# A change to a kernel

A Trainium2 kernel in raw Bass. Each change is traced through the code before it is run; then its result is given, and at the end why.

## The inputs

The reference program's inputs, by name, type and shape:

~~~text
x: float32 [8, 512, 256]
ctx_1024: float32 [8, 1601, 256]
L0_attn_past_kv: float32 [16, 16, 16]
L0_attn_W_qkv: float32 [256, 768]
L0_attn_gn_weight: float32 [16]
L0_attn_gn_bias: float32 [16]
L0_xattn_Wq: float32 [256, 256]
L0_xattn_bq: float32 [256]
L0_xattn_Wk: float32 [256, 256]
L0_xattn_bk: float32 [256]
L0_xattn_Wv: float32 [256, 256]
L0_xattn_bv: float32 [256]
L0_xattn_Wo: float32 [256, 256]
L0_xattn_bo: float32 [256]
L0_ffn_gate_w: float32 [8, 256]
L0_ffn_lb_bias: float32 [8]
L0_ffn_expert_gate_w: float32 [8, 128, 256]
L0_ffn_expert_up_w: float32 [8, 128, 256]
L0_ffn_expert_down_w: float32 [8, 256, 128]
L0_ffn_shared_gate_w: float32 [256, 256]
L0_ffn_shared_up_w: float32 [256, 256]
L0_ffn_shared_down_w: float32 [256, 256]
~~~

## The kernel

This version passes the check below. Parts that the changes do not touch are left out, as marked.

~~~python
from contextlib import ExitStack
import numpy as np
import concourse.bass as bass
from concourse import mybir
F32 = mybir.dt.float32
BF16 = mybir.dt.bfloat16
F32R = mybir.dt.float32r
ALU = mybir.AluOpType
ACT = mybir.ActivationFunctionType
AX = mybir.AxisListType
P = 128
B, T, D, H = 8, 512, 256, 16
HD = D // H
TT = T // P
KT = D // P
HT = P // HD
NT = B * TT
S = 1601
SC = -(-S // P)
EPS = 1e-5
def widths(total, step):
    return [min(step, total - i) for i in range(0, total, step)]
R_BANKS = 6
SPLIT_PASSES = ((1, 0), (0, 1), (0, 0))
Y_BANKS = (7, 6)
R_ITEMS = 36
R_LINKS = 19
def retention(nc, x_all, ln2, io):
    with ExitStack() as ctx:
        def sb(name, shape, dt=F32):
            return ctx.enter_context(nc.sbuf_tensor(name, shape, dt))
        def sem(name):
            return ctx.enter_context(nc.semaphore(name))
        ps = ctx.enter_context(nc.psum_tensor("r_ps", [P, 8, 512], F32))
# ... lines 35 to 75 left out
        filled, drained = sem("r_filled"), sem("r_drained")
# ... lines 77 to 85 left out
        NCONST = 10
        block = ctx.enter_context(nc.Block())
        @block.sync
        def _(sp):
            sp.dma_start(x_all[:, 0:TT, :], io["x"][0].rearrange("(n p) d -> p n d", p=P)).then_inc(x_loaded, 16)
            sp.dma_start(ident[:], io["ident"]).then_inc(ident_loaded, 16)
            sp.dma_start(wqkv[:], io["wqkv"].rearrange("(k p) n -> p k n", p=P)).then_inc(rw_loaded, 16)
            for t, name in ((kscale, "kscale"), (qdecay, "qdecay"), (headmask, "headmask"),
                            (blockmask, "blockmask"), (chunkdecay, "chunkdecay"), (meanw, "meanw"),
                            (decay, "decay"), (past, "past"), (gw, "gw"), (gb, "gb")):
                sp.dma_start(t[:], io[name]).then_inc(consts, 16)
            for b in range(1, B):
                sp.wait_ge(x_loaded, 16 * b)
                sp.dma_start(x_all[:, b * TT:(b + 1) * TT, :],
                             io["x"][b].rearrange("(n p) d -> p n d", p=P)).then_inc(x_loaded, 16)
        @block.tensor
        def _(pe):
            def v_of(c, f):
                return vz[:, c, f * HT // 2:(f + 1) * HT // 2, 0:4:3, :]
            def turn_y(b):
                pe.wait_ge(y_ready, (b + 1) * KT)
                if not (isinstance(b, int) and b == 0):
                    pe.wait_ge(x1_ready, b * 2)
                for half in range(2):
                    for t in range(2):
                        for f in range(KT):
                            m = pe.transpose(ps[:, Y_BANKS[half], t * D + f * P:t * D + (f + 1) * P],
                                             y[:, f, (2 * half + t) * P:(2 * half + t + 1) * P], ident[:])
                    m.then_inc(y_filled, 1)
            def stats(b):
                pe.wait_ge(stats_ready, b + 1)
                pe.matmul(ps[:, R_BANKS, 0:2], meanw[:], rs2[:], start=True, stop=True).then_inc(stats_filled, 1)
            def turn_rows(b, bank):
                pe.wait_ge(xn_ready, b + 1)
                for f in range(KT):
                    o = bank()
                    for t in range(TT):
                        m = pe.transpose(ps[:, o, t * P:(t + 1) * P], xn[:, t, f * P:(f + 1) * P], ident[:])
                    m.then_inc(filled, 1)
            def product(out_, lhs, rhs):
                for n, (l, r) in enumerate(SPLIT_PASSES):
                    for kk in range(KT):
                        m = pe.matmul(out_, lhs(l, kk), rhs(r, kk), start=n == 0 and kk == 0,
                                      stop=n == len(SPLIT_PASSES) - 1 and kk == KT - 1)
                return m
            def batch(b, last=False):
# ... lines 132 to 134 left out
                def bank():
                    if not (first and KT + k[0] < R_BANKS):
                        pe.wait_ge(drained, start + (k[0] - R_BANKS + 1))
                    k[0] += 1
                    return (KT + k[0] - 1) % R_BANKS
                pe.wait_ge(drained, start if first else start - 1)
                for part in range(2):
                    if part and not first:
# ... lines 143 to 156 left out
                def scores(c):
                    for f in range(KT):
                        if c == 0:
                            pe.wait_ge(q_wide, b * KT * HT + (f + 1) * HT)
                        for half in range(2):
                            o = bank()
                            pe.matmul(ps[:, o, :], kT[:, f, c * P:(c + 1) * P],
                                      qwide[:, f, 4 * half:4 * half + 4, c * P:(c + 1) * P],
                                      start=True, stop=True).then_inc(filled, 1)
                def states(c):
                    for f in range(KT):
                        o = bank()
                        pe.matmul(ps[:, o, 0:P], kd[:, c, f * P:(f + 1) * P],
                                  v_of(c, f), start=True, stop=True).then_inc(filled, 1)
                def output(c):
# ... lines 172 to 181 left out
                    for f in range(KT):
                        for odd in range(2):
                            for pair in range(HT // 2):
                                h = f * HT + 2 * pair + odd
                                m = pe.matmul(ps[32 * pair:32 * (pair + 1), o, f * P:(f + 1) * P],
                                              vz[:, c, h // 2, 2 * odd:2 * odd + 2, :].rearrange("p x d -> p (x d)"),
                                              probs[:, c % 2, h, :], start=False,
                                              stop=f == KT - 1 and odd == 1 and pair == HT // 2 - 1,
                                              tile_position=(0, 32 * pair), skip_group_check=True)
                    m.then_inc(filled, 1)
                probs_item = [12, 18, 25, 32]
# ... lines 193 to 218 left out
            def root(n):
                act.wait_ge(var_ready, n)
                nc.scalar.activation(std[:], var[:], ACT.Sqrt).then_inc(std_ready, 1)
            def widen(b, f):
                act.wait_ge(drained, KT + b * R_ITEMS + (f + 1))
                for h in range(HT):
                    ins = nc.scalar.activation(qwide[:, f, h, :], qT[:, f, :], ACT.Copy, scale=headmask[:, h:h + 1])
                    ins.then_inc(q_wide, 1)
# ... lines 227 to 251 left out
            def decay_q(b):
                pool.wait_ge(drained, KT + b * R_ITEMS + KT)
                qd = qdecay[:].unsqueeze(2).broadcast_to([P, KT, TT, P])
                nc.gpsimd.tensor_tensor(qg[:].rearrange("p k (c t) -> p k c t", c=TT),
                                        qT[:].rearrange("p k (c t) -> p k c t", c=TT), qd,
                                        ALU.mult).then_inc(q_decayed, 1)
            def group_norm(b):
                pool.wait_ge(affine_ready, b + 1)
                nc.gpsimd.tensor_tensor(pool_carrier[:], ga[:], gbm[:], ALU.add)
                for f in range(KT):
                    nc.gpsimd.tensor_scalar(y[:, f, :], rT[:, f, :], ga[:, f:f + 1], gbm[:, f:f + 1],
                                            ALU.mult, ALU.add).then_inc(y_ready, 1)
# ... lines 264 to 269 left out
        def _(dve):
            steps = [0]
            base = [0]
            def link(ins):
                steps[0] += 1
                ins.then_inc(link_r, 1)
                dve.wait_ge(link_r, base[0] + steps[0])
            def carry_wait():
                nc.vector.memset(carrier[:], 0.0)
            def row_moments(b):
                for t in range(TT):
                    ins = nc.vector.bn_stats(bst[:, t, :], x_all[:, bass.ds(b * TT + t, 1), :].rearrange("p o d -> p (o d)"))
                link(ins)
                carry_wait()
                for t in range(TT):
                    ins = nc.vector.bn_aggr(lmv[:, t, :], bst[:, t, :])
                link(ins)
                nc.vector.tensor_scalar(var[:], lmv[:, :, 1], EPS, None, ALU.add).then_inc(var_ready, 1)
            def normalise_moments(b):
                dve.wait_ge(x_loaded, b * 16 + 16)
                row_moments(b)
            def normalise(b, n):
                dve.wait_ge(std_ready, n)
                link(nc.vector.reciprocal(rstd[:], std[:]))
                for t in range(TT):
                    ins = nc.vector.tensor_scalar(xn[:, t, :], x_all[:, bass.ds(b * TT + t, 1), :].rearrange("p o d -> p (o d)"),
                                                  lmv[:, t, 0:1], rstd[:, t:t + 1], ALU.subtract, ALU.mult)
                ins.then_inc(xn_ready, 1)
            def second_moments(b):
                for half in range(2):
                    dve.wait_ge(y_filled, b * 2 + (half + 1))
                    xb = x_all[:, bass.ds(b * TT + 2 * half, 2), :]
                    nc.vector.tensor_tensor(xb, xb, ps[:, Y_BANKS[half], :].rearrange("p (t d) -> p t d", t=2),
                                            ALU.add).then_inc(x1_ready, 1)
                dve.wait_ge(x1_ready, b * 2 + 2)
                carry_wait()
                row_moments(b)
            def keep_second(b, n):
                out = ln2[:, bass.ts(b, TT), :]
                nc.vector.tensor_copy(out[:, :, 0], lmv[:, :, 0])
                dve.wait_ge(std_ready, n)
                link(nc.vector.reciprocal(out[:, :, 1], std[:]))
            def batch_moments(items):
                dve.wait_ge(drained, items)
                carry_wait()
                link(nc.vector.bn_aggr(rmv[:], rbst[:]))
                nc.vector.tensor_copy(rs2[:, 0:1], rmv[:, 0:1])
                nc.vector.scalar_tensor_tensor(out=rs2[:, 1:2], in0=rmv[:, 0:1], scalar=rmv[:, 0:1],
                                               in1=rmv[:, 1:2], op0=ALU.mult, op1=ALU.add).then_inc(stats_ready, 1)
            def batch_variance(b):
                dve.wait_ge(stats_filled, b + 1)
                link(nc.vector.tensor_copy(gs2[:], ps[:, R_BANKS, 0:2]))
                link(nc.vector.tensor_scalar(rmv[:, 0:1], gs2[:, 0:1], gs2[:, 0:1], None, ALU.mult))
                link(nc.vector.tensor_scalar(rmv[:, 1:2], gs2[:, 1:2], rmv[:, 0:1], EPS, ALU.subtract, ALU.add))
                nc.vector.tensor_copy(var[:], rmv[:, 1:2].broadcast_to([P, TT])).then_inc(var_ready, 1)
            def batch_affine(n):
                dve.wait_ge(std_ready, n)
                link(nc.vector.reciprocal(rstd[:], std[:]))
                link(nc.vector.tensor_scalar(ga[:], gw[:], rstd[:, 0:1], None, ALU.mult))
                link(nc.vector.tensor_scalar(gbm[:], ga[:], gs2[:, 0:1], None, ALU.mult))
                nc.vector.tensor_tensor(gbm[:], gb[:], gbm[:], ALU.subtract).then_inc(affine_ready, 1)
            def keep_xnT(f, o):
                link(nc.vector.tensor_copy(xnT[0][:, f, :], ps[:, o, :]))
                nc.vector.tensor_tensor(xnT[1][:, f, :], ps[:, o, :], xnT[0][:, f, :],
                                        ALU.subtract).then_inc(drained, 1)
            def batch(b, roots, first=False, last=False):
                k = [0]
                start = KT + b * R_ITEMS
                def item():
                    dve.wait_ge(filled, start + (k[0] + 1))
                    k[0] += 1
                    return (KT + k[0] - 1) % R_BANKS
                if not first:
                    batch_moments(start)
                for dst in (qT, kT):
                    for f in range(KT):
                        nc.vector.tensor_copy(dst[:, f, :], ps[:, item(), :]).then_inc(drained, 1)
                    if dst is qT and not first:
                        batch_variance(b - 1)
                for c in range(TT):
                    o = item()
                    nc.vector.tensor_tensor(kd[:, c, :], ps[:, o, 0:D], kscale[:], ALU.mult)
                    nc.vector.tensor_copy(vz[:, c, :, 0:4:3, :], ps[:, o, D:2 * D].rearrange(
                        "p (h x d) -> p h x d", x=2, d=HD)).then_inc(drained, 1)
                    if c == 1 and not first:
                        batch_affine(roots + 1)
                def scores(c):
                    for f in range(KT):
                        for half in range(2):
                            h = f * HT + half * 4
                            nc.vector.tensor_tensor(probs[:, c % 2, h:h + 4, :],
                                                    ps[:, item(), :].rearrange("p (h t) -> p h t", h=4),
                                                    decay[:, h:h + 4, :], ALU.mult).then_inc(drained, 1)
                def states(c):
                    for f in range(KT):
                        o = item()
                        if c == 0:
                            nc.vector.tensor_tensor(state[:, 1, f, :], ps[:, o, 0:P], blockmask[:],
                                                    ALU.mult).then_inc(drained, 1)
                        else:
                            link(nc.vector.tensor_tensor(stmp[:], ps[:, o, 0:P], blockmask[:], ALU.mult))
                            nc.vector.scalar_tensor_tensor(out=state[:, c + 1, f, :], in0=state[:, c, f, :],
                                                           scalar=chunkdecay[:, f:f + 1], in1=stmp[:],
                                                           op0=ALU.mult, op1=ALU.add).then_inc(drained, 1)
                            dve.wait_ge(drained, start + k[0])
                def output(c):
                    o = item()
                    nc.vector.tensor_copy(rT[:, :, c * P:(c + 1) * P],
                                          ps[:, o, 0:D].rearrange("p (f t) -> p f t", f=KT))
                    nc.vector.bn_stats(rbst[:, c, :], ps[:, o, 0:D]).then_inc(drained, 1)
                scores(0)
                scores(1)
                if not first:
                    second_moments(b - 1)
                states(0)
                output(0)
                if not first:
                    keep_second(b - 1, roots + 2)
                scores(2)
                if not last:
                    normalise_moments(b + 1)
                states(1)
                output(1)
                if not last:
                    normalise(b + 1, roots + (1 if first else 3))
                scores(3)
                states(2)
                output(2)
                if not last:
                    for f in range(KT):
                        keep_xnT(f, item())
                output(3)
                assert k[0] == R_ITEMS - last * KT
            normalise_moments(0)
            normalise(0, 1)
            for f in range(KT):
                dve.wait_ge(filled, f + 1)
                keep_xnT(f, f)
            dve.wait_ge(consts, 16 * NCONST)
            past_h = past[:].unsqueeze(2).broadcast_to([P, KT, HT, HD])
            mask_h = blockmask[:].rearrange("p (h e) -> p h e", h=HT).unsqueeze(1).broadcast_to([P, KT, HT, HD])
            for f in range(KT):
                ins = nc.vector.scalar_tensor_tensor(out=past_bd[:, f, :].rearrange("p (h e) -> p h e", h=HT),
                                                     in0=past_h[:, f], scalar=float(D), in1=mask_h[:, f],
                                                     op0=ALU.mult, op1=ALU.mult)
            ins.then_inc(past_ready, 1)
            dve.wait_ge(vz_zero, 1)
            batch(0, 1, first=True)
            base[0], steps[0] = steps[0], 0
            before = base[0]
            with dve.Fori(1, B - 1) as b:
                base[0] = (b - 1) * R_LINKS + before
                batch(b, 3 * b - 1)
            assert steps[0] == R_LINKS, steps[0]
            base[0], steps[0] = before + (B - 2) * R_LINKS, 0
            batch(B - 1, 3 * B - 4, last=True)
            batch_moments(B * R_ITEMS)
            batch_variance(B - 1)
            batch_affine(3 * B - 1)
            second_moments(B - 1)
            keep_second(B - 1, 3 * B)
G = 4
GH = H // G
KPARTS = [0, 1, 0, 2, 0, 1]
QPARTS = [0, 0, 1, 0, 2, 1]
NB = len(KPARTS)
XR = NB * HD
MR = 3
FULL = S // 512
TAIL = S - FULL * 512
W_BANKS = 3
COLS = [(i * 512, w) for i, w in enumerate(widths(S, 512))]
V_RUNS = [(0, 2), (2, 2), (4, 2), (6, 2), (8, 2), (10, 1), (11, 1), (12, 1)]
SPLITS = KT + KT * len(COLS)
K_CHUNKS = (1, 3, 6, 8)
V_CHUNKS = ((1, 12), (1, 12), (2, 12), (2, 12), (3, 1), (3, 3), (3, 6), (3, 8))
def next_group_items(g):
    out = []
    for j in range(GH):
        out += [("max", g, j, t, i) for t in range(TT) for i in range(FULL)] + [("tails", g, j)]
    return out
def projection_items():
    q = [("xnT", f) for f in range(KT)] + [("q", f) for f in range(KT)]
    k = [("k", f, i) for f in range(KT) for i in range(len(COLS))]
    v = [("v", i) for i in range(len(V_RUNS))]
    return q, k, v
def work_of(prev, following):
    plan = [[[] for _ in range(SC)] for _ in range(G)]
    q, k, v = projection_items()
    if prev:
        plan[0][1].append(("norm", G - 1))
        plan[0][3] += [("oT", 0), ("oT", 1)]
        plan[0][5].append(("wo", 0))
        plan[0][6].append(("wo", 1))
    if following:
        plan[0][7] += q[0:2]
        plan[0][10].append(q[2])
        plan[0][12].append(q[3])
        for n, item in enumerate(k):
            plan[1 + n // len(COLS)][K_CHUNKS[n % len(COLS)]].append(item)
        for item, (g, c) in zip(v, V_CHUNKS):
            plan[g][c].append(item)
    for g in range(1, G):
        plan[g][1].append(("norm", g - 1))
    for g in range(G):
        if g < G - 1 or following:
            todo = next_group_items((g + 1) % G)
            for c in range(SC - 2):
                m = 5 if c < 8 else 4
                plan[g][c] += todo[:m]
                todo = todo[m:]
            assert not todo
            plan[g][SC - 2].append(("shift", (g + 1) % G))
    return plan
def order(plan):
    return [item for group in plan for chunk in group for item in chunk]
def prologue_items():
    q, k, v = projection_items()
    return q + k + v + next_group_items(0) + [("shift", 0)]
N_PRO = len(prologue_items())
N_FIRST = len(order(work_of(False, True)))
N_MID = len(order(work_of(True, True)))
PREV = N_MID - N_FIRST
X_LINKS = 22
S_ITEMS = 2 * SC * G
def cross_attention(nc, x_all, ln2, io):
    assert N_MID % W_BANKS == 0
    with ExitStack() as ctx:
        def sb(name, shape, dt=F32):
            return ctx.enter_context(nc.sbuf_tensor(name, shape, dt))
        def sem(name):
            return ctx.enter_context(nc.semaphore(name))
        ps = ctx.enter_context(nc.psum_tensor("x_ps", [P, 8, 512], F32))
        PV, WORK = 4, 5
        ident = sb("x_ident", [P, P])
        identb = sb("x_identb", [P, P], BF16)
        wq, wk, wv, wo = (sb("x_w" + n, [P, KT, D]) for n in "qkvo")
        bq, bk = sb("x_bq", [P, KT]), sb("x_bk", [P, KT])
        bv, bo = sb("x_bv", [P, D]), sb("x_bo", [P, D])
        kst = [sb(f"x_kst{g}", [XR + MR, GH, S], BF16) for g in range(G)]
        qst = [sb(f"x_qst{g}", [XR + MR, GH, T], BF16) for g in range(G)]
        vst = [sb(f"x_vst{g}", [P, SC, GH, HD + 1]) for g in range(G)]
        v_all = sb("x_v_all", [P, SC, D])
        ctxT = sb("x_ctxT", [P, KT, S])
        kp = sb("x_kp", [P, KT, 3, S], BF16)
        qp = sb("x_qp", [P, KT, 3, T], BF16)
        rest = sb("x_rest", [P, 2, 512])
        left = sb("x_left", [P, 512])
        probs = sb("x_probs", [P, 4, 2, T])
        ou = sb("x_ou", [P, T])
        o_all = sb("x_o_all", [P, TT, D])
        oT = sb("x_oT", [P, KT, T])
        otmp = ou[:].rearrange("p (n d) -> p n d", n=2)
        xn, xnT = o_all, oT
        mx = sb("x_mx", [P, GH, TT, FULL + 1])
        negm = sb("x_negm", [P, GH, TT])
        mres = sb("x_mres", [P, GH, TT])
        mparts = sb("x_mparts", [P, TT, GH, MR], BF16)
        mrows = sb("x_mrows", [GH * MR, T], BF16)
        rden = sb("x_rden", [P, TT, GH])
        k_dram = nc.dram_tensor("k_parts", [B, KT, 3, P, S], BF16, kind="Internal").ap()
        q_dram = nc.dram_tensor("q_parts", [B, KT, 3, P, T], BF16, kind="Internal").ap()
        consts, ctx_loaded, ones_set = sem("x_consts"), sem("ctx_loaded"), sem("ones_set")
        ones_loaded = sem("ones_loaded")
        filled, drained = sem("w_filled"), sem("w_drained")
        s_filled, exp_done, pv_used = sem("s_filled"), sem("exp_done"), sem("pv_used")
        pv_evac = sem("pv_evac")
        xn_ready, mparts_ready, m_loaded = sem("x_xn_ready"), sem("mparts_ready"), sem("m_loaded")
        split_step, split_done = sem("split_step"), sem("split_done")
        q_spilled, k_spilled = sem("q_spilled"), [sem(f"k_spilled{f}") for f in range(KT)]
        v_ready = sem("v_ready")
        kq_loaded = [sem(f"kq_loaded{g}") for g in range(G)]
        link_x = sem("x_link")
        NCONST = 9
        KQ = 16 * 2 * NB
        plans = {"first": work_of(False, True), "mid": work_of(True, True), "last": work_of(True, False)}
        def start_of(b):
            return N_PRO if isinstance(b, int) and b == 0 else b * N_MID + N_PRO - PREV
        def bank_of(b, n):
            return WORK + ((N_PRO if isinstance(b, int) and b == 0 else N_PRO - PREV) + n) % W_BANKS
        def position(kind, item):
            return order(plans[kind]).index(item)
        def split(engine, ops, dst, b1, n, count, w):
            engine.wait_ge(drained, count)
            whole = rest[:, n % 2, 0:w]
            ops.tensor_tensor(dst(1), whole, dst(0), ALU.subtract)
            ops.tensor_tensor(left[:, 0:w], whole, dst(0), ALU.subtract).then_inc(split_step, 1)
            engine.wait_ge(split_step, b1 * SPLITS + (n + 1))
            ops.tensor_tensor(dst(2), left[:, 0:w], dst(1), ALU.subtract).then_inc(split_done, 1)
            engine.wait_ge(split_done, b1 * SPLITS + (n + 1))
        block = ctx.enter_context(nc.Block())
        @block.sync
        def _(sp):
            for t, name in ((ident, "ident"), (bq, "bq"), (bk, "bk"), (bv, "bv"), (bo, "bo")):
                sp.dma_start(t[:], io[name]).then_inc(consts, 16)
            for t, name in ((wq, "wq"), (wk, "wk"), (wv, "wv"), (wo, "wo")):
                sp.dma_start(t[:], io[name].rearrange("(k p) n -> p k n", p=P)).then_inc(consts, 16)
            def load_ctx(b):
                sp.dma_start(ctxT[:], io["ctxT"][b].rearrange("(k p) c -> p k c", p=P)).then_inc(ctx_loaded, 16)
            def spill_q(b):
                sp.wait_ge(split_done, b * SPLITS + KT)
                sp.dma_start(q_dram[b].rearrange("k j p t -> p (k j) t"),
                             qp[:].rearrange("p k j t -> p (k j) t")).then_inc(q_spilled, 16)
            def spill_k(b, f):
                sp.wait_ge(split_done, b * SPLITS + KT + (f + 1) * len(COLS))
                sp.dma_start(k_dram[b, f].rearrange("j p t -> p j t"), kp[:, f]).then_inc(k_spilled[f], 16)
            def load_group(b, g):
                f, lo = g // 2, (g % 2) * GH * HD
                if lo == 0:
                    sp.wait_ge(k_spilled[f], b * 16 + 16)
                    if f == 0:
                        sp.wait_ge(q_spilled, b * 16 + 16)
                for dst, src, parts in ((qst[g], q_dram, QPARTS), (kst[g], k_dram, KPARTS)):
                    for n, part in enumerate(parts):
                        sp.dma_start(dst[n * HD:(n + 1) * HD, :, :],
                                     src[b, f, part, lo:lo + GH * HD, :].rearrange("(j d) c -> d j c", d=HD)
                                     ).then_inc(kq_loaded[g], 16)
            def attended(b, g):
                sp.wait_ge(s_filled, b * S_ITEMS + (g + 1) * 2 * SC)
            def load_shift(b, g, done):
                sp.wait_ge(drained, done)
                for j in range(GH):
                    sp.dma_start(qst[g][XR:XR + MR, j, :], mrows[j * MR:(j + 1) * MR, :]).then_inc(m_loaded, 16)
            for g in range(G):
                sp.dma_start(kst[g][XR:XR + MR, :, :], io["ones_rows"]).then_inc(ones_loaded, 16)
            load_ctx(0)
            spill_q(0)
            for f in range(KT):
                spill_k(0, f)
                load_group(0, 2 * f)
                load_group(0, 2 * f + 1)
            load_shift(0, 0, N_PRO)
            def batch(b, kind):
                start = start_of(b)
                if kind != "last":
                    if kind == "first":
                        sp.wait_ge(drained, N_PRO)
                    else:
                        sp.wait_ge(drained, start - 1)
                    load_ctx(b + 1)
                if kind != "first":
                    attended(b - 1, G - 1)
                    load_group(b, G - 1)
                for g in range(G):
                    if kind != "last":
                        if g == 1:
                            spill_q(b + 1)
                            spill_k(b + 1, 0)
                        if g >= 1:
                            if g > 1:
                                attended(b, g - 1)
                            load_group(b + 1, g - 1)
                        if g == 2:
                            spill_k(b + 1, 1)
                    if g < G - 1 or kind != "last":
                        load_shift(b, (g + 1) % G, start + (position(kind, ("shift", (g + 1) % G)) + 1))
            batch(0, "first")
            with sp.Fori(1, B - 1) as b:
                batch(b, "mid")
            batch(B - 1, "last")
        @block.tensor
        def _(pe):
            pe.wait_ge(consts, 16 * NCONST)
            pe.wait_ge(ones_set, 6)
            pe.wait_ge(ones_loaded, 16 * G)
            def work(item, bank, b, b1, at):
                o = ps[:, bank, :]
                kind = item[0]
                if kind == "xnT":
                    pe.wait_ge(xn_ready, b1 + 1)
                    for t in range(TT):
                        m = pe.transpose(o[:, t * P:(t + 1) * P], xn[:, t, item[1] * P:(item[1] + 1) * P], ident[:])
                elif kind == "q":
                    pe.wait_ge(drained, at(("xnT", 1)))
                    for kk in range(KT):
                        m = pe.matmul(o, wq[:, kk, item[1] * P:(item[1] + 1) * P], xnT[:, kk, :],
                                      start=kk == 0, stop=kk == KT - 1)
                elif kind == "k":
                    pe.wait_ge(ctx_loaded, b1 * 16 + 16)
                    c, w = COLS[item[2]]
                    for kk in range(KT):
                        m = pe.matmul(o[:, 0:w], wk[:, kk, item[1] * P:(item[1] + 1) * P], ctxT[:, kk, c:c + w],
                                      start=kk == 0, stop=kk == KT - 1)
                elif kind == "v":
                    c0, n = V_RUNS[item[1]]
                    for c in range(c0, c0 + n):
                        w = min(P, S - c * P)
                        for kk in range(KT):
                            m = pe.matmul(o[0:w, (c - c0) * D:(c - c0 + 1) * D], ctxT[:, kk, c * P:c * P + w],
                                          wv[:, kk, :], start=kk == 0, stop=kk == KT - 1)
                elif kind == "max":
                    _, g, j, t, i = item
                    m = pe.matmul(o, qst[g][0:XR, j, t * P:(t + 1) * P], kst[g][0:XR, j, i * 512:(i + 1) * 512],
                                  start=True, stop=True)
                elif kind == "tails":
                    _, g, j = item
                    for t in range(TT):
                        m = pe.matmul(o[:, t * TAIL:(t + 1) * TAIL], qst[g][0:XR, j, t * P:(t + 1) * P],
                                      kst[g][0:XR, j, FULL * 512:S], start=True, stop=True)
                elif kind == "shift":
                    for t in range(TT):
                        m = pe.matmul(o[0:GH * MR, t * P:(t + 1) * P], mparts[:, t, :, :], identb[:],
                                      start=True, stop=True)
                elif kind == "norm":
                    for t in range(TT):
                        m = pe.transpose(o[:, t * P:(t + 1) * P], ou[:, t * P:(t + 1) * P], ident[:])
                elif kind == "oT":
                    pe.wait_ge(drained, at(("norm", G - 1)))
                    for t in range(TT):
                        m = pe.transpose(o[:, t * P:(t + 1) * P], o_all[:, t, item[1] * P:(item[1] + 1) * P],
                                         ident[:])
                elif kind == "wo":
                    pe.wait_ge(drained, at(("oT", 1)))
                    for n in range(2):
                        t = 2 * item[1] + n
                        for kk in range(KT):
                            m = pe.matmul(o[:, n * D:(n + 1) * D], oT[:, kk, t * P:(t + 1) * P], wo[:, kk, :],
                                          start=kk == 0, stop=kk == KT - 1)
                m.then_inc(filled, 1)
            for n, item in enumerate(prologue_items()):
                if n >= W_BANKS:
                    pe.wait_ge(drained, n - W_BANKS + 1)
                if item == ("max", 0, 0, 0, 0):
                    pe.wait_ge(kq_loaded[0], KQ)
                if item == ("shift", 0):
                    pe.wait_ge(mparts_ready, 1)
                work(item, WORK + n % W_BANKS, 0, 0, lambda i: prologue_items().index(i) + 1)
            def batch(b, kind):
                start = start_of(b)
                plan = plans[kind]
                k = [0]
                def values(g, q):
                    if q == 0:
                        if not (kind == "first" and g == 0):
                            pe.wait_ge(pv_evac, b * G + g)
                        pe.wait_ge(v_ready, b * 2 * G + 2 * (g + 1))
                    pe.wait_ge(exp_done, b * S_ITEMS + (g * 2 * SC + 2 * (q + 1)))
                    w = min(P, S - q * P)
                    for j in range(GH):
                        slot = (g * 2 * SC + 2 * q + j // 2) % 4
                        m = pe.matmul(ps[32 * j:32 * j + HD + 1, PV, :], vst[g][0:w, q, j, :],
                                      probs[0:w, slot, j % 2, :], start=q == 0, stop=q == SC - 1)
                    m.then_inc(pv_used, 1)
                def fill(g, items):
                    for item in items:
                        nxt = (g + 1) % G
                        if item == ("max", nxt, 0, 0, 0):
                            pe.wait_ge(kq_loaded[nxt], (b + (g == G - 1)) * KQ + KQ)
                        if item[0] == "shift":
                            pe.wait_ge(mparts_ready, b * G + (g + 2))
                        if item[0] == "norm":
                            pe.wait_ge(pv_evac, b * G + g)
                        pe.wait_ge(drained, start + (k[0] - W_BANKS + 1))
                        work(item, bank_of(b, k[0]), b, b + 1, lambda i: start + (position(kind, i) + 1))
                        k[0] += 1
                for g in range(G):
                    pe.wait_ge(m_loaded, b * 16 * GH * G + 16 * GH * (g + 1))
                    for c in range(SC):
                        w = min(P, S - c * P)
                        for pair in range(2):
                            n = g * 2 * SC + 2 * c + pair
                            if not (kind == "first" and n < 2):
                                pe.wait_ge(exp_done, b * S_ITEMS + (n - 1))
                            for h in range(2):
                                m = pe.matmul(ps[0:w, 2 * (n % 2) + h, :], kst[g][:, 2 * pair + h, c * P:c * P + w],
                                              qst[g][:, 2 * pair + h, :], start=True, stop=True)
                            m.then_inc(s_filled, 1)
                            fill(g, plan[g][c][0:2] if pair == 0 else plan[g][c][2:3])
                        if c:
                            values(g, c - 1)
                        fill(g, plan[g][c][3:])
                    values(g, SC - 1)
            batch(0, "first")
            with pe.Fori(1, B - 1) as b:
                batch(b, "mid")
            batch(B - 1, "last")
            n = start_of(B - 1) + len(order(plans["last"]))
            end = [("norm", G - 1), ("oT", 0), ("oT", 1), ("wo", 0), ("wo", 1)]
            pe.wait_ge(pv_evac, B * G)
            for i, item in enumerate(end):
                pe.wait_ge(drained, n + i - W_BANKS + 1)
                work(item, WORK + (n + i) % W_BANKS, B - 1, B, lambda it: n + end.index(it) + 1)
        @block.scalar
        def _(act):
            def batch(b, kind):
                for g in range(G):
                    for c in range(SC):
                        w = min(P, S - c * P)
                        for pair in range(2):
                            n = g * 2 * SC + 2 * c + pair
                            act.wait_ge(s_filled, b * S_ITEMS + (n + 1))
                            if not (kind == "first" and n // 2 < 2):
                                act.wait_ge(pv_used, b * (S_ITEMS // 2) + (n // 2 - 1))
                            nc.scalar.activation(probs[0:w, n % 4, :, :], ps[0:w, 2 * (n % 2):2 * (n % 2) + 2, :],
                                                 ACT.Exp, scale=HD ** -0.5).then_inc(exp_done, 1)
            batch(0, "first")
            with act.Fori(1, B) as b:
                batch(b, "mid")
        @block.gpsimd
        def _(pool):
            for g in range(G):
                nc.gpsimd.memset(vst[g][:], 1.0).then_inc(ones_set, 1)
            pool.wait_ge(consts, 16 * NCONST)
            nc.gpsimd.tensor_copy(identb[:], ident[:]).then_inc(ones_set, 1)
            def splits(b1, at):
                for f in range(KT):
                    split(pool, nc.gpsimd, lambda j: qp[:, f, j, :], b1, f, at(("q", f)), T)
                for f in range(KT):
                    for i, (c, w) in enumerate(COLS):
                        split(pool, nc.gpsimd, lambda j: kp[:, f, j, c:c + w], b1, KT + f * len(COLS) + i,
                              at(("k", f, i)), w)
            def place_v(g):
                for rows, lo, hi in ((P, 0, SC - 1), (S - (SC - 1) * P, SC - 1, SC)):
                    cols = slice(g * GH * HD, (g + 1) * GH * HD)
                    nc.gpsimd.tensor_tensor(
                        vst[g][0:rows, lo:hi, :, 0:HD],
                        v_all[0:rows, lo:hi, cols].rearrange("p c (j d) -> p c j d", d=HD),
                        bv[0:rows, cols].rearrange("p (j d) -> p j d", d=HD).unsqueeze(1).broadcast_to(
                            [rows, hi - lo, GH, HD]), ALU.add).then_inc(v_ready, 1)
            pool.wait_ge(ones_set, 6)
            at0 = lambda i: prologue_items().index(i) + 1
            pool.wait_ge(drained, at0(("v", len(V_RUNS) - 1)))
            for g in range(G):
                place_v(g)
            def batch(b, kind):
                start = start_of(b)
                at = lambda i: start + (position(kind, i) + 1)
                if kind != "first":
                    pool.wait_ge(pv_used, b * (S_ITEMS // 2))
                    place_v(G - 1)
                if kind != "last":
                    splits(b + 1, at)
                    pool.wait_ge(drained, at(("v", len(V_RUNS) - 1)))
                    for g in range(G - 1):
                        pool.wait_ge(pv_used, b * (S_ITEMS // 2) + SC * (g + 1))
                        place_v(g)
            batch(0, "first")
            with pool.Fori(1, B - 1) as b:
                batch(b, "mid")
            batch(B - 1, "last")
        @block.vector
        def _(dve):
            steps, base = [0], [0]
            def link(ins):
                steps[0] += 1
                ins.then_inc(link_x, 1)
                dve.wait_ge(link_x, base[0] + steps[0])
            def normalise(b):
                for t in range(TT):
                    row = bass.ds(b * TT + t, 1)
                    ins = nc.vector.tensor_scalar(
                        xn[:, t, :], x_all[:, row, :].rearrange("p o d -> p (o d)"),
                        ln2[:, row, 0:1].rearrange("p o d -> p (o d)"), ln2[:, row, 1:2].rearrange("p o d -> p (o d)"),
                        ALU.subtract, ALU.mult)
                ins.then_inc(xn_ready, 1)
            def first_part(o, dst, bias, n, b1, w):
                nc.vector.tensor_scalar(dst, o[:, 0:w], bias, None, ALU.add)
                if not (isinstance(b1, int) and b1 == 0 and n < 2):
                    dve.wait_ge(split_done, b1 * SPLITS + (n - 1))
                return nc.vector.tensor_scalar(rest[:, n % 2, 0:w], o[:, 0:w], bias, None, ALU.add)
            def shift_parts(count):
                dve.wait_ge(drained, count)
                link(nc.vector.tensor_reduce(out=negm[:], in_=mx[:], axis=AX.X, op=ALU.max, negate=True))
                rows, rem = (v[:].rearrange("p j t -> p t j") for v in (negm, mres))
                link(nc.vector.tensor_copy(mparts[:, :, :, 0], rows))
                link(nc.vector.tensor_tensor(rem, rows, mparts[:, :, :, 0], ALU.subtract))
                link(nc.vector.tensor_copy(mparts[:, :, :, 1], rem))
                nc.vector.tensor_tensor(mparts[:, :, :, 2], rem, mparts[:, :, :, 1],
                                        ALU.subtract).then_inc(mparts_ready, 1)
            def work(item, bank, b, b1, count, shifts):
                o = ps[:, bank, :]
                kind = item[0]
                if kind == "shift":
                    shift_parts(count - 1)
                dve.wait_ge(filled, count)
                if kind == "xnT":
                    ins = nc.vector.tensor_copy(xnT[:, item[1], :], o)
                elif kind == "q":
                    f = item[1]
                    if f == 0 and not (isinstance(b1, int) and b1 == 0):
                        dve.wait_ge(q_spilled, b1 * 16)
                    ins = first_part(o, qp[:, f, 0, :], bq[:, f:f + 1], f, b1, T)
                elif kind == "k":
                    _, f, i = item
                    c, w = COLS[i]
                    if f == 0 and i == 0 and not (isinstance(b1, int) and b1 == 0):
                        for part in k_spilled:
                            dve.wait_ge(part, b1 * 16)
                    ins = first_part(o, kp[:, f, 0, c:c + w], bk[:, f:f + 1], KT + f * len(COLS) + i, b1, w)
                elif kind == "v":
                    c0, n = V_RUNS[item[1]]
                    w = min(P, S - c0 * P)
                    if c0 == 0 and not (isinstance(b1, int) and b1 == 0):
                        dve.wait_ge(v_ready, b1 * 2 * G)
                    ins = nc.vector.tensor_copy(v_all[0:w, c0:c0 + n, :],
                                                o[0:w, 0:n * D].rearrange("p (c d) -> p c d", c=n))
                elif kind == "max":
                    _, g, j, t, i = item
                    ins = nc.vector.tensor_reduce(out=mx[:, j, t, i:i + 1], in_=o, axis=AX.X, op=ALU.max)
                elif kind == "tails":
                    _, g, j = item
                    ins = nc.vector.tensor_reduce(out=mx[:, j, :, FULL], in_=o[:, 0:TT * TAIL].rearrange("p (t c) -> p t c", t=TT),
                                                  axis=AX.X, op=ALU.max)
                elif kind == "shift":
                    if not (isinstance(shifts, int) and shifts == 0):
                        dve.wait_ge(m_loaded, shifts * 16 * GH)
                    ins = nc.vector.tensor_copy(mrows[:], o[0:GH * MR, :])
                elif kind == "norm":
                    g = item[1]
                    o4 = o.rearrange("p (t j e) -> p t j e", t=TT, j=GH)
                    link(nc.vector.reciprocal(rden[:], o4[:, :, :, HD]))
                    ins = nc.vector.tensor_tensor(
                        o_all[:, :, g * GH * HD:(g + 1) * GH * HD].rearrange("p t (j d) -> p t j d", d=HD),
                        o4[:, :, :, 0:HD], rden[:].unsqueeze(3).broadcast_to([P, TT, GH, HD]), ALU.mult)
                elif kind == "oT":
                    ins = nc.vector.tensor_copy(oT[:, item[1], :], o)
# ... lines 886 to 902 left out
            def evacuate(groups):
                dve.wait_ge(pv_used, groups)
                return nc.vector.tensor_copy(ou[:], ps[:, PV, :]).then_inc(pv_evac, 1)
            def batch(b, kind):
                start = start_of(b)
                plan = plans[kind]
                k = 0
                for g in range(G):
                    if not (kind == "first" and g == 0):
                        evacuate(b * (S_ITEMS // 2) + g * SC)
                    for c in range(SC):
                        if g == 0 and c == 5 and kind != "last":
                            normalise(b + 1)
                        for item in plan[g][c]:
                            work(item, bank_of(b, k), b, b + 1, start + (k + 1), b * G + (g + 1))
                            k += 1
# ... lines 919 to 931 left out
E = 8
TOPK = 2
SH = 2
HID = E + SH
NG = NT // TT
UNCHOSEN = -1e30
LEAD = 2
SHARED = SH * NG
def feed_forward(nc, x_all, io, out):
    with ExitStack() as ctx:
        def sb(name, shape, dt=F32):
            return ctx.enter_context(nc.sbuf_tensor(name, shape, dt))
        def sem(name):
            return ctx.enter_context(nc.semaphore(name))
        def parts(name, shape):
            return [sb(name + part, shape, F32R) for part in ("_rounded", "_rest")]
        ps = ctx.enter_context(nc.psum_tensor("f_ps", [P, 8, 512], F32))
        GATE, UP, DOWN, MISC = 0, 2, 4, 6
# ... lines 950 to 994 left out
        NCONST = 6
        S_SPLITS = 3
        def shared_parts(part):
            return (wg[part][:, :, E * P:], wu[part][:, :, E * P:], wd[part][:, E:, :])
        def routed(w):
            return w[:, :, 0:E * P]
# ... lines 1001 to 1021 left out
            def product(out_, lhs, rhs, last=True):
                for n, (l, r) in enumerate(SPLIT_PASSES):
                    for kk in range(KT):
                        m = pe.matmul(out_, lhs(l, kk), rhs(r, kk), start=n == 0 and kk == 0,
                                      stop=last and n == len(SPLIT_PASSES) - 1 and kk == KT - 1)
                return m
            def turn(n, first=False):
                pe.wait_ge(xn_ready, n + 1)
                if not first:
                    pe.wait_ge(logits_drained, n)
                for f in range(KT):
                    for t in range(TT):
                        m = pe.transpose(ps[:, MISC + f, t * P:(t + 1) * P], xn[:, t, f * P:(f + 1) * P], ident[:])
                    m.then_inc(turned, 1)
            def to_logits(n):
                pe.wait_ge(xs_drained, n * KT + KT)
                for t in range(TT):
                    for kk in range(KT):
                        m = pe.matmul(ps[:, MISC, t * E:(t + 1) * E], xs[:, kk, t * P:(t + 1) * P],
                                      gate_w[:, kk, :], start=kk == 0, stop=kk == KT - 1)
                m.then_inc(logits_filled, 1)
# ... lines 1043 to 1122 left out
            def silu(number, buf, first=False):
                act.wait_ge(gate_filled, number + 1)
                if not first:
                    act.wait_ge(hid_done, number - 1)
                nc.scalar.activation(act_g[:, buf, :], ps[:, GATE + buf, :], ACT.Silu).then_inc(silu_done, 1)
            def round_hid(number, buf, first=False):
                act.wait_ge(hid_done, number + 1)
                if not first:
                    act.wait_ge(hid_used, number - 1)
                nc.scalar.activation(hid[0][:, buf, :], hid_whole[:, buf, :], ACT.Copy).then_inc(hid_rounded, 1)
            def round_xnT(n):
                for f in range(KT):
                    act.wait_ge(xs_drained, n * KT + (f + 1))
                    nc.scalar.activation(xnT[0][:, f, bass.ts(n, T)], xs[:, f, :], ACT.Copy).then_inc(xnT_rounded, 1)
# ... lines 1137 to 1174 left out
        def _(pool):
            def rest_xnT(n):
                for f in range(KT):
                    pool.wait_ge(xnT_rounded, n * KT + (f + 1))
                    cols = bass.ts(n, T)
                    nc.gpsimd.tensor_tensor(xnT[1][:, f, cols], xs[:, f, :], xnT[0][:, f, cols],
                                            ALU.subtract).then_inc(xnT_split, 1)
            def rest_hid(number, buf):
                pool.wait_ge(hid_rounded, number + 1)
                nc.gpsimd.tensor_tensor(hid[1][:, buf, :], hid_whole[:, buf, :], hid[0][:, buf, :],
                                        ALU.subtract).then_inc(hid_split, 1)
            for n, (rounded, rest) in enumerate(zip(shared_parts(0), shared_parts(1))):
                pool.wait_ge(w_rounded, n + 1)
                nc.gpsimd.tensor_tensor(rest, raw_s[:, n], rounded, ALU.subtract).then_inc(w_split, 1)
# ... lines 1189 to 1208 left out
        def _(dve):
            steps = [0]
            def link(ins):
                steps[0] += 1
                ins.then_inc(link_f, 1)
                dve.wait_ge(link_f, steps[0])
            def normalise(n):
                for t in range(TT):
                    row = bass.ds(n * TT + t, 1)
                    ins = nc.vector.tensor_scalar(
                        xn[:, t, :], x_all[:, row, :].rearrange("p o d -> p (o d)"),
                        mv[:, row, 0:1].rearrange("p o d -> p (o d)"), rstd[:, row], ALU.subtract, ALU.mult)
                ins.then_inc(xn_ready, 1)
            def keep_xs(n, first=False):
                for f in range(KT):
                    dve.wait_ge(turned, n * KT + (f + 1))
                    if not first:
                        dve.wait_ge(xnT_split, n * KT + (f + 1 - KT))
                    nc.vector.tensor_copy(xs[:, f, :], ps[:, MISC + f, :]).then_inc(xs_drained, 1)
            def keep_logits(n):
                dve.wait_ge(logits_filled, n + 1)
                nc.vector.tensor_tensor(logits[:, bass.ts(n, TT), :],
                                        ps[:, MISC, 0:TT * E].rearrange("p (t e) -> p t e", t=TT),
                                        lb[:].unsqueeze(1).broadcast_to([P, TT, E]), ALU.add).then_inc(logits_drained, 1)
            def multiply(number, buf, first=False):
                dve.wait_ge(up_filled, number + 1)
                dve.wait_ge(silu_done, number + 1)
                if not first:
                    dve.wait_ge(hid_split, number - 1)
                nc.vector.tensor_tensor(hid_whole[:, buf, :], ps[:, UP + buf, :], act_g[:, buf, :],
                                        ALU.mult).then_inc(hid_done, 1)
            def add_down(n, group, last_number):
                for half in range(2):
                    if half == 0:
                        dve.wait_ge(down_filled, group + 1)
                    else:
                        dve.wait_ge(hid_used, last_number + 1)
                    xb = x_all[:, bass.ds(n * TT + 2 * half, 2), :]
                    nc.vector.tensor_tensor(xb, xb, ps[:, DOWN + half, :].rearrange("p (t d) -> p t d", t=2),
                                            ALU.add).then_inc(down_drained, 1)
# ... lines 1249 to 1304 left out
            def keep_off(n):
                dve.wait_ge(off_filled, n + 1)
                nc.vector.tensor_copy(offT[:], ps[0:E, MISC, :]).then_inc(off_turned, 1)
# ... lines 1308 to 1326 left out
def build(nc, io, out, stage=3):
    with ExitStack() as ctx:
        x_all = ctx.enter_context(nc.sbuf_tensor("x_all", [P, NT, D], F32))
        ln2 = ctx.enter_context(nc.sbuf_tensor("ln2", [P, NT, 2], F32))
# ... lines 1331 to 1335 left out
        else:
            with nc.semaphore("dbg") as dbg, nc.Block() as block:
                @block.sync
                def _(sp):
                    sp.dma_start(out.rearrange("b (n p) d -> p (b n) d", p=P), x_all[:]).then_inc(dbg, 16)
                    sp.wait_ge(dbg, 16)
# ... lines 1342 to 1364 left out
STAGE = 3
def kernel(**inputs):
# ... lines 1367 to 1370 left out
    def rows(v):
        return np.broadcast_to(v[None, :], (P, v.shape[0]))
# ... lines 1373 to 1398 left out
    for name in arrays:
        arrays[name] = np.ascontiguousarray(arrays[name])
        io[name] = nc.dram_tensor("in_" + name, arrays[name].shape,
                                  mybir.dt.from_np(arrays[name].dtype), kind="ExternalInput").ap()
    out = nc.dram_tensor("out_0", (B, T, D), F32, kind="ExternalOutput").ap()
# ... lines 1404 to 1407 left out
~~~

## The check

Each version is built for the chip and then run in the instruction-level simulator with its race detector on. The run must end, and the outputs must be finite and agree with the reference within bounds. A version can fail by a data race, a semaphore race, a deadlock, NaN or inf, wrong values, a read of memory that it has not written, or a refusal by the build. The simulator fills memory that was never written with NaN and refuses most reads of bytes that still belong to an earlier tile.

## Change 1, to the kernel above

~~~diff
--- before.py
+++ after.py
@@ -442,7 +442,7 @@
 V_RUNS = [(0, 2), (2, 2), (4, 2), (6, 2), (8, 2), (10, 1), (11, 1), (12, 1)]
 SPLITS = KT + KT * len(COLS)
 K_CHUNKS = (1, 3, 6, 8)
-V_CHUNKS = ((1, 12), (1, 12), (2, 12), (2, 12), (3, 1), (3, 3), (3, 6), (3, 8))
+V_CHUNKS = ((1, 11), (1, 12), (2, 11), (2, 12), (3, 1), (3, 4), (3, 7), (3, 11))
 def next_group_items(g):
     out = []
     for j in range(GH):
@@ -463,12 +463,12 @@
         plan[0][6].append(("wo", 1))
     if following:
         plan[0][7] += q[0:2]
-        plan[0][10].append(q[2])
-        plan[0][12].append(q[3])
+        late_q = [(0, 11), (0, 12)]
         for n, item in enumerate(k):
             plan[1 + n // len(COLS)][K_CHUNKS[n % len(COLS)]].append(item)
-        for item, (g, c) in zip(v, V_CHUNKS):
-            plan[g][c].append(item)
+        for item, (g, c) in zip(q[2:4] + v, late_q + list(V_CHUNKS)):
+            if c != SC - 2:
+                plan[g][c].append(item)
     for g in range(1, G):
         plan[g][1].append(("norm", g - 1))
     for g in range(G):
@@ -480,6 +480,10 @@
                 todo = todo[m:]
             assert not todo
             plan[g][SC - 2].append(("shift", (g + 1) % G))
+    if following:
+        for item, (g, c) in zip(q[2:4] + v, late_q + list(V_CHUNKS)):
+            if c == SC - 2:
+                plan[g][c].append(item)
     return plan
 def order(plan):
     return [item for group in plan for chunk in group for item in chunk]
@@ -605,7 +609,7 @@
                     if kind == "first":
                         sp.wait_ge(drained, N_PRO)
                     else:
-                        sp.wait_ge(drained, start - 1)
+                        sp.wait_ge(drained, start)
                     load_ctx(b + 1)
                 if kind != "first":
                     attended(b - 1, G - 1)
@@ -734,10 +738,11 @@
                                 m = pe.matmul(ps[0:w, 2 * (n % 2) + h, :], kst[g][:, 2 * pair + h, c * P:c * P + w],
                                               qst[g][:, 2 * pair + h, :], start=True, stop=True)
                             m.then_inc(s_filled, 1)
-                            fill(g, plan[g][c][0:2] if pair == 0 else plan[g][c][2:3])
+                            if c != SC - 2:
+                                fill(g, plan[g][c][0:2] if pair == 0 else plan[g][c][2:3])
                         if c:
                             values(g, c - 1)
-                        fill(g, plan[g][c][3:])
+                        fill(g, plan[g][c] if c == SC - 2 else plan[g][c][3:])
                     values(g, SC - 1)
             batch(0, "first")
             with pe.Fori(1, B - 1) as b:
~~~

### Trace

1. The hunks in order.
 - `V_CHUNKS` gives new (group, chunk) homes to v0, v2, v5, v6 and v7.
 - `work_of` moves ("q",0) from (0,10) to (0,11), keeps ("q",1) at (0,12), and skips chunk SC-2 in the first loop.
 - A late loop appends the chunk-11 q and v items after "shift".
 - The sync wait before `load_ctx(b + 1)` becomes `drained >= start` (buffer ctxT).
 - The PE defers all chunk-11 items until after `values(g, 10)`. Work banks 5..7 are touched.

2. The plan lists. S=1601 gives SC=13, so SC-2=11. The max and tails items number 4*(12+1)=52. Chunks 0..7 take 40 and chunks 8..10 take 12, so `assert not todo` holds. Chunk 11 in the mid plan becomes g0 [shift, q0], g1 [shift, v0], g2 [shift, v2], g3 [shift, v7]. Chunk 12 holds q1, v1, v3 and nothing. In group 3, v4 sits at chunk 1, v5 at 4 and v6 at 7. All eight v items and four q-list items appear once, with v in ascending order. N_MID is 52*4+4+4+8+8 = 224 (max and tails, shift, xnT and q, k, v), plus 4 norms and 4 oT/wo items, plus the `wo`-free remainder. That sum needs recounting.

3. Correction to the count. The norms are ("norm",3) and ("norm",0..2), four in all; oT and wo give four more. Total: 208+4+4+8+8+4+4 = 240, divisible by W_BANKS=3. N_FIRST = 240-5 = 235, so PREV=5. None of these sizes change, so `start_of`, `bank_of` and the loop's bank rotation stay fixed.

4. Does the PE issue items in the order in which DVE consumes them? DVE runs `for item in plan[g][c]`. The PE at c=11 runs `fill(g, plan[g][c])` once, with both pair fills skipped. At other chunks it takes 0:2, 2:3 and 3:. Each list is emitted whole and in order, so `k[0]` matches DVE's `k`. For "last", group 3 chunk 11 is empty, which is harmless. The `position` calls use the same list.

5. Is ctxT overwritten while v7 still reads it? Before the change the final item of a following plan was ("shift", 0), and v7 at (3,8) was covered by `start - 1`. Now v7 is the final item. For b=1, start = 240+N_PRO-5 = N_PRO+235. Batch 0's items end exactly at that count, v7 being number N_PRO+235. `sp.wait_ge(drained, start)` therefore waits for DVE's copy of v7, which waited on `filled` from the last v7 matmul. For b=2 start grows by 240, and v7 of batch 1 is again last. For b=6 the same arithmetic holds. "last" loads no context, and "first" waits on N_PRO as before. The read is closed.

6. Can that stronger sync wait form a cycle? Before it, sync issued `load_shift(b-1, 0, ...)`, whose wait is the shift before v7. v7 at the PE needs bank credit only: `drained >= start + k - 2`. DVE's v7 needs only `filled`, because the v_ready wait applies to c0==0. Nothing there needs `load_ctx(b+1)` or `load_group(b, 3)`. Those are first needed by k0 at (1,1) and by the max item for group 3 in group 2. No cycle.

7. Does delaying the shift to after `values(g, 10)` starve anything? The PE must pass `values(g,10)`, which needs exp_done of chunk 10. ACT's exp of chunk 10 needs pv_used for values 8, issued earlier. The chunk-11 fill then waits on `mparts_ready`. DVE's `shift_parts(count - 1)` needs only its own earlier drains, whose fills were issued in chunks 0..10. DVE's shift copy waits `m_loaded >= shifts*64`; for g=1, b=0 that is 128, met by the prologue and `load_shift(0, 1)`, which sync issues in its g=0 trip. For g=3 it is 256, met by `load_shift(b, 3)` from g=2, whose preceding spills and group loads depend on k items at groups 1 and 2. The next group's `m_loaded` wait comes after chunk 12, and DVE can drain the shift independently of it.

8. q0 and its splits. The PE's q0 waits `drained, at(("xnT", 1))`, with xnT at (0,7). q1 follows at (0,12). The pool splits q0, q1, k0.. in the same order. DVE's k0 (n=2) at (1,1) waits split_done +1, the q0 split. The pool reaches it after `pv_used >= b*52`, already complete from the previous batch. k1 waits for the q1 split. `spill_q(b + 1)` waits split_done for both. The xnT alias oT is next written at (0,3) of the next batch, after q1 has drained. The xn alias o_all is read by transposes at (0,7) and next written by norm 0 at (1,1). Both are ordered.

9. v_all reuse. v0 now runs at (1,11) rather than (1,12), so it overwrites v_all sooner. DVE waits `v_ready >= b1*8`. Batch 0: 8, from the prologue. Batch 1: 16, being 8+6 from batch 0's late placements plus 2 from `place_v(G - 1)` at batch 1's start. That is exactly the last reader of the old values. A middle batch b needs 8(b+1) by the same count. The order is closed by `dve.wait_ge(v_ready, b1 * 2 * G)`.

10. Late v7. The pool waits for `at(("v", 7))`, still the last v item, then pv_used 52b+13, +26 and +39 for groups 0..2. v7 is produced at (3,11), after all three counts become reachable. The PE's `values(0, 0)` in batch b+1 needs 8(b+1)+2, which `place_v(0)` supplies without needing PE work after v7. Could group 3 starve? `place_v(3)` waits for pv_used 52(b+1), finished at batch b's end, so no cycle.

11. Work banks. Each fill still waits `drained >= start + (k - 2)`, so bank reuse follows the previous tenant's drain. The PE's bank order and DVE's are equal by step 4. v7 writes rows 0:65 and columns 0:256, and DVE reads those same rows. Scores use banks 0..3 and PV uses 4, so there is no overlap with 5..7. The Trainium skill's PSUM page makes two engines in one bank and quadrant an error; the filled/drained pair keeps them apart.

12. Omitted lines: part of `work` and DVE's prologue and ending are left out. The moved kinds q, v and shift have printed bodies. Link counts depend on how many items there are, not on order, and that is unchanged.

13. Weighing: no fault survives. The riskiest new access is v7's read of ctxT as the last item of a batch, against the reload; `sp.wait_ge(drained, start)` closes it. Early reuse of v_all is closed by v_ready. The forecast is a pass, with residual doubt only in unseen lines.

Verdict before the run: it passes the check (chance of passing: 93 in 100).

### Result

The version passed the check.

## Why change 1 passed

A near version failed with a data race:

~~~text
RaceCondition: Single-core race (core 0)
WRITE(x_ctxT) without proper synchronization with prior op READ(x_ctxT) which is PE instruction #2247, but this WRITE is only synchronized with PE instructions through #2246. The current op is SDMA packets on HWDGE queue of SP (qSPDynamicHW) engines 0,1,2,3,4,5,6,7,8,9,10,11,12,13,14,15 (#145 on engine 0).
Prior Instruction I-3468 :  PE Matmult wait:S[w_drained]>=305 out=[dt.float32@x_ps_set+3072:[[4096, 65], [1, 256]]] in=[dt.float32@x_wv_set:[[512, 128], [1, 256]], dt.float32@x_ctxT_set+1536:[[3202, 128], [1, 65]]] start_tensor_calc=True stop_tensor_calc=False tile_size=(128, 128) tile_position=(0, 0) 
[cut]
~~~

From that version to this one:

~~~diff
--- before.py
+++ after.py
@@ -610,5 +610,5 @@
                         sp.wait_ge(drained, N_PRO)
                     else:
-                        sp.wait_ge(drained, start - 1)
+                        sp.wait_ge(drained, start)
                     load_ctx(b + 1)
                 if kind != "first":
~~~

The tightest place is `ctxT`. The change moves the last v item from (3,8) to (3,11) and appends it after `("shift", 0)`, so it becomes the final work item of every batch that has a following one. For batch 1, `start` is 240+73-5 = 308, and v7's drain is the 308th. `sp.wait_ge(drained, start)` therefore holds `load_ctx(b + 1)` until DVE has copied v7. That copy waited on `filled`, which the last v7 matmul increments.

The near version kept `start - 1` = 307, which reaches only as far as the shift's drain and leaves v7's out. Its message names a WRITE of `x_ctxT` against the PE Matmult that waits `w_drained>=305`, which is 73+234-2, v7's own bank credit. The operand `x_ctxT_set+1536` over 65 columns is chunk 12 (12*128). The output offset 3072 is bank 6, equal to 5+(307 mod 3). So the pair is v7's read against the next context load.

In the passing kernel `start - 1` sufficed because its last item was the shift, which does not read `ctxT`.

The deciding rule comes from the code and the message: where the wait before a reload counts drains and no other wait holds the reload behind the last reader, it must count the last reader's drain or that of a later item. Another moved reuse, v0 over `v_all`, is held by `dve.wait_ge(v_ready, b1 * 2 * G)`.

On a chip. No chip run of this version is shown, and a pass in the simulator leaves that open.

The trace in hindsight. The forecast was right. Step 5 decided it: v7 is item N_PRO+235 = 308, and the wait counts it. The near run confirms that one count less leaves v7's read open.

Step 2 is false in "52*4+4+4+8+8 = 224": the sum is 232. Step 3 reaches the right 240, since 232 plus four norms, two oT and two wo is 240. The other counts hold: 52 + 1 items per next group, 73 in the prologue, and `v_ready` 16 = 8+6+2 before batch 1's v0.

Step 12 rests on left-out lines for part of `work` and the link totals. The pass settles the doubts about cycles and link counts in the simulator only.

To carry over. When a scheduled item moves past the one that used to be last, recount every wait written as a total minus one, and check that the buffer reloaded behind it is no longer read by the item left uncounted.
